# A change to a kernel

A Trainium2 kernel in raw Bass. Each change is traced through the code before it is run; then its result is given, and at the end why.

## The inputs

From the reference program:

~~~python
kernel_name = 'mk_seq_preln_d1_jaxref_r8_d5b1f8'
~~~

The reference program's inputs, by name, type and shape:

~~~text
L0_attn_x: float32 [4, 512, 128]
L0_attn_norm_in_w: float32 [128]
L0_attn_conv_w: float32 [128, 1, 4]
L0_attn_conv_b: float32 [128]
L0_attn_q_w: float32 [128, 1024]
L0_attn_k_w: float32 [128, 1024]
L0_attn_v_w: float32 [128, 1024]
L0_attn_out_w: float32 [1024, 128]
L0_attn_alpha_w: float32 [128, 1024]
L0_attn_alpha_b: float32 [1024]
L0_attn_beta_w: float32 [128, 16]
L0_attn_beta_b: float32 [16]
L0_attn_head_norm_w: float32 [16, 64]
L0_attn_u1_w: float32 [128, 64]
L0_attn_u1_b: float32 [64]
L0_attn_u2_w: float32 [64, 128]
L0_attn_u2_b: float32 [128]
L0_attn_ff_norm_w: float32 [128]
L0_attn_ff_w1: float32 [128, 512]
L0_attn_ff_w3: float32 [128, 512]
L0_attn_ff_w2: float32 [512, 128]
L0_ffn_wqkv: float32 [2, 128, 1536]
L0_ffn_q_scale: float32 [2, 64]
L0_ffn_k_scale: float32 [2, 64]
L0_ffn_wo: float32 [2, 512, 128]
L0_ffn_ln_g: float32 [2, 128]
L0_ffn_ln_b: float32 [2, 128]
L0_ffn_w1: float32 [2, 128, 682]
L0_ffn_b1: float32 [2, 682]
L0_ffn_w2: float32 [2, 341, 128]
L0_ffn_b2: float32 [2, 128]
~~~

## The kernel

This version passes the check below. Parts that the changes do not touch are left out, as marked.

~~~python
from contextlib import ExitStack
import numpy as np
import concourse.bass as bass
from concourse import mybir
F32 = mybir.dt.float32
ALU = mybir.AluOpType
ACT = mybir.ActivationFunctionType
AX = mybir.AxisListType
P = 128
B, T, D = 4, 512, 128
C = 128
NC = T // C
TOK = B * T
H, DK = 16, 64
HP = H // 2
LEVELS = 7
HALF = C // 2
KCONV = 4
R = 64
# ... lines 20 to 23 left out
        self.sem = ctx.enter_context(nc.semaphore(name))
        self.per = per
    def at(self, hp, b, k=None):
        k = self.per if k is None else k
        return hp * (B * self.per) + ((b + 1) * self.per + k)
def view(t, offset, dims, parts=P, part0=0):
    row = 1
    for s in t.shape[1:]:
        row *= s
    return bass.AP(tensor=t, offset=part0 * row + offset, ap=[[row, parts]] + [list(d) for d in dims])
def halves(t, offset, n, second, count, outer=None, parts=P, part0=0):
    dims = [[2 * n, count // (2 * n)], [1, n]] if n > 1 else [[2, count // 2]]
    return view(t, offset + (n if second else 0), ([outer] if outer else []) + dims, parts, part0)
def level_consts():
    j = np.arange(C)[:, None]
    masks = np.zeros((C, LEVELS, NC * HALF), np.float32)
    for l in range(LEVELS):
        n = 1 << l
        i = np.arange(HALF)[None, :]
# ... lines 43 to 46 left out
def stage_a(nc, io, keep, per_batch):
    with ExitStack() as ctx:
        sb = lambda n, s: ctx.enter_context(nc.sbuf_tensor("a_" + n, s, F32))
        ps = lambda n, s: ctx.enter_context(nc.psum_tensor("a_" + n, s, F32))
        sig = lambda n, per=1: Signal(ctx, nc, "a_" + n, per)
# ... lines 52 to 60 left out
        pX = ps("pX", [P, T]); pM = ps("pM", [P, T]); pV = ps("pV", [P, T]); pR = ps("pR", [P, T])
        pG = ps("pG", [P, T]); pU = ps("pU", [P, T]); pB = ps("pB", [P, NC * H])
# ... lines 63 to 82 left out
        def at(s, b, k=None):
            return s.at(0, 0, k) if isinstance(b, int) and b == 0 else b * s.per + (s.per + (k or s.per))
        def before(s, b, k=None):
# ... lines 86 to 94 left out
        def _(pe):
# ... lines 96 to 99 left out
            with pe.Fori(0, B) as b:
                pe.wait_ge(x_in, b * 16 + 16)
                pe.wait_ge(x_copied.sem, before(x_copied, b))
                for c in range(NC):
                    last = nc.tensor.transpose(pX[:, c * C:(c + 1) * C], xs[:, c, :], ident[:, :])
# ... lines 105 to 122 left out
                for c in range(NC):
                    last = nc.tensor.matmul(pB[:, c * H:(c + 1) * H], hs[:, c * C:(c + 1) * C], beta_w[:, :],
# ... lines 125 to 156 left out
        def _(dve):
# ... lines 158 to 162 left out
            with dve.Fori(0, B) as b:
                dve.wait_ge(mean_mm.sem, at(mean_mm, b))
                dve.wait_ge(x_copied.sem, at(x_copied, b))
                nc.vector.tensor_tensor(xm[:, :], xc[:, :], pM[:, :], ALU.subtract).then_inc(centred.sem, 1)
# ... lines 167 to 182 left out
                nc.vector.tensor_scalar(cv[:, :], hpad[:, 0:T], conv_w[:, 0:1], conv_b[:, 0:1],
                                        ALU.mult, ALU.add).then_inc(conv.sem, 1)
                for k in range(1, KCONV):
                    dve.wait_ge(conv.sem, at(conv, b, k))
                    nc.vector.scalar_tensor_tensor(out=cv[:, :], in0=hpad[:, k:k + T], scalar=conv_w[:, k:k + 1],
                                                   in1=cv[:, :], op0=ALU.mult, op1=ALU.add).then_inc(conv.sem, 1)
                dve.wait_ge(beta_mm.sem, at(beta_mm, b))
                dve.wait_ge(beta_done.sem, before(beta_done, b))
                nc.vector.tensor_tensor(bz[:, :, :], pB[:, :].rearrange("p (c h) -> p c h", c=NC),
                                        view(beta_b, 0, [[0, NC], [1, H]]), ALU.add).then_inc(beta_sum.sem, 1)
        @block.gpsimd
        def _(pool):
            pool.sem_inc(kept.sem, 3)
            with pool.Fori(0, B) as b:
                pool.wait_ge(x_copied.sem, at(x_copied, b))
                nc.gpsimd.tensor_copy(xT[:, b, :], xc[:, :]).then_inc(kept.sem, 1)
                pool.wait_ge(normed.sem, at(normed, b))
                nc.gpsimd.tensor_copy(xnT[:, b, :], xn[:, :]).then_inc(kept.sem, 1)
                pool.wait_ge(silu_h.sem, at(silu_h, b))
                nc.gpsimd.tensor_copy(hT[:, b, :], hs[:, :]).then_inc(kept.sem, 1)
def stage_b(nc, io, keep):
    with ExitStack() as ctx:
        sb = lambda n, s: ctx.enter_context(nc.sbuf_tensor("b_" + n, s, F32))
        ps = lambda n, s: ctx.enter_context(nc.psum_tensor("b_" + n, s, F32))
        sig = lambda n, per=1: Signal(ctx, nc, "b_" + n, per)
        ident, hT, beta, acc = keep["ident"], keep["hT"], keep["beta"], keep["acc"]
        wqka = sb("wqka", [P, 3, HP, P]); wv = sb("wv", [P, HP, P]); wo = sb("wo", [P, HP, D])
        hn = sb("hn", [P, HP]); ab = sb("ab", [P, HP])
        wc = sb("wc", [P, 3, P]); abc = sb("abc", [P, 1]); woc = sb("woc", [P, D])
        masks = sb("masks", [P, LEVELS, NC * HALF]); ident4 = sb("ident4", [P, NC * C]); sel = sb("sel", [P, 2])
        sqb = sb("sqb", [P, 2, T]); qs = sb("qs", [P, T]); kr = sb("kr", [P, T]); al = sb("al", [P, T])
        ka = sb("ka", [P, T])
        kq = [sb(f"kq{i}", [P, 2, T]) for i in range(2)]
        tot = sb("tot", [P, T]); totc = [sb(f"totc{i}", [P, NC]) for i in range(2)]
        nrm = sb("nrm", [P, 2, NC, 2]); nre = sb("nre", [P, 2, NC, 2])
        rn = [sb(f"rn{i}", [P, 2, NC, 2]) for i in range(2)]
        bk = sb("bk", [P, NC, 2]); bk2 = sb("bk2", [P, NC, 2 * DK])
        bv = [sb(f"bv{i}", [P, NC, 2, DK]) for i in range(2)]
        em = sb("em", [P, 2 * LEVELS + 4, T])
        yz = [None] + [sb(f"yz{l}", [P, 2, NC * C]) for l in range(1, LEVELS)]
# ... lines 223 to 234 stand in the diff
                 (wqka[:, 1], io["k_w"].rearrange("d (h n) -> d h n", h=HP)),
                 (wqka[:, 2], io["alpha_w"].rearrange("d (h n) -> d h n", h=HP)),
                 (wv[:, :, :], io["v_w"].rearrange("d (h n) -> d h n", h=HP)),
                 (wo[:, :, :], io["out_w"].rearrange("(h p) d -> p h d", p=P)),
                 (hn[:, :], io["head_norm_w"].rearrange("(a b) d -> (b d) a", b=2)),
                 (ab[:, :], io["alpha_b"].rearrange("(h p) -> p h", p=P)),
                 (masks[:, :, :], io["masks"]),
                 (sel[:, :], io["sel"])]
        with nc.Block() as block:
            @block.sync
            def _(sp):
                with nc.allow_non_contiguous_dma(reason="small per-channel vectors"):
                    for dst, src in loads:
                        sp.dma_start(dst, src).then_inc(weights_in, 16)
            @block.vector
            def _(dve):
                for t in [em, *tt, *mt]:
                    nc.vector.memset(t[:], 0.0)
                for c in range(NC):
                    nc.vector.tensor_copy(ident4[:, c * C:(c + 1) * C], ident[:, :])
                dve.wait_ge(weights_in, 16 * len(loads))
                nc.vector.tensor_tensor(wo[:, :, :], wo[:, :, :], view(hn, 0, [[1, HP], [0, D]]),
# ... lines 257 to 267 stand in the diff
                      o_mm, su_mm, yT_mm, out_mm)
        q_read, k_read, alpha_done, norm_sqrt = sig("q_read", 2), sig("k_read", 2), sig("alpha_done"), sig("norm_sqrt")
        u_copy, y_copy, kh_copy, rms_sqrt, yT_copy = (sig("u_copy", NC), sig("y_copy", 2 * (LEVELS - 1)), sig("kh_copy"),
                                                      sig("rms_sqrt"), sig("yT_copy"))
# ... lines 272 to 278 stand in the diff
                       o_done, s_done, y_sum, y_recip, acc_done)
        kr_up, tot_up, tT_start, mt_up, y_sq, y_norm = (sig("kr_up", LEVELS), sig("tot_up", LEVELS), sig("tT_start", 2),
                                                       sig("mt_up", 2 * LEVELS), sig("y_sq"), sig("y_norm"))
        pool_signals = (kr_up, tot_up, tT_start, mt_up, y_sq, y_norm)
        wc_ready = ctx.enter_context(nc.semaphore("b_wc_ready"))
        woc_ready = ctx.enter_context(nc.semaphore("b_woc_ready"))
        def tile(c):
            return slice(c * C, (c + 1) * C)
        def m_slot(l, h):
# ... lines 288 to 293 stand in the diff
            dims = [[2, T >> (l + 1)]] + ([[0, n_rep]] if n_rep > 1 else [])
            return view(t, off + (1 if second else 0), ([[0, outer]] if outer else []) + dims)
        block = ctx.enter_context(nc.Block())
        @block.tensor
        def _(pe):
            for s in pe_signals:
                pe.sem_inc(s.sem, s.per)
            def chain_x(hp, b, c):
                p = 1 - b % 2
                pe.wait_ge(s_done.sem, s_done.at(hp, b, 2 * c))
# ... lines 304 to 313 stand in the diff
                    pe.wait_ge(t_up.sem, t_up.at(hp, b - 1))
                    pe.wait_ge(bv_done.sem, bv_done.at(hp, b - 1))
                else:
                    pe.wait_ge(x_done.sem, x_done.at(hp, b, c))
                for h in range(2):
                    rhs = bv[p][:, 0, h, :] if c == 0 else xsb[:, h, :]
                    mm = nc.tensor.matmul(cu[:, h * DK:(h + 1) * DK], tt[p][:, h, 1, tile(c)], rhs,
                                          start=True, stop=True)
                mm.then_inc(u_mm.sem, 1)
            def chain_o(hp, b, c):
                p = 1 - b % 2
                pe.wait_ge(u_copy.sem, u_copy.at(hp, b, c + 1))
                if c == 0:
                    pe.wait_ge(mt_up.sem, mt_up.at(hp, b - 1))
# ... lines 328 to 342 stand in the diff
                if l == 0:
                    pe.wait_ge(kq_start.sem, kq_start.at(hp, b))
                else:
                    pe.wait_ge(kq_up.sem, kq_up.at(hp, b, l))
                    pe.wait_ge(kr_up.sem, kr_up.at(hp, b, l))
                for h in range(2):
                    if l == 0:
                        pe.wait_ge(diag_done.sem, diag_done.at(hp, b, h + 1))
                    else:
                        pe.wait_ge(lvl_done.sem, lvl_done.at(hp, b, 2 * (l - 1) + h + 1))
                    for c in range(NC):
                        mm = nc.tensor.matmul(
                            view(lv, h * 512 + c * HALF, [[NC * HALF, 2], [1, HALF]]), kr[rows(h), tile(c)],
# ... lines 356 to 384 stand in the diff
                if b == 0:
                    pe.wait_ge(wc_ready, hp * 2 + 2)
                pe.wait_ge(kh_copy.sem, kh_copy.at(hp, b - 1))
                nc.tensor.matmul(pj[:, :], wc[:, 0, :], hb, start=True, stop=True).then_inc(q_mm.sem, 1)
                pe.wait_ge(lvl_done.sem, lvl_done.at(hp, b - 1))
                nc.tensor.matmul(lv[:, 0, :], wc[:, 1, :], hb, start=True, stop=True).then_inc(k_mm.sem, 1)
                nc.tensor.matmul(lv[:, 1, :], wc[:, 2, :], hb, start=True, stop=True).then_inc(a_mm.sem, 1)
                chain_u(hp, b, 0)
                pe.wait_ge(q_read.sem, q_read.at(hp, b))
                for c in range(NC):
                    mm = nc.tensor.matmul(pj[:, tile(c)], hT[:, b, tile(c)], wv[:, hp, :], start=True, stop=True)
                mm.then_inc(v_mm.sem, 1)
                chain_o(hp, b, 0)
                pe.wait_ge(k_read.sem, k_read.at(hp, b))
                for i in range(2):
                    for c in range(NC):
                        mm = nc.tensor.matmul(lv[:, 0, (i * NC + c) * 2:(i * NC + c) * 2 + 2], sqb[:, i, tile(c)],
                                              sel[:, :], start=True, stop=True)
                mm.then_inc(ssq_mm.sem, 1)
                chain_x(hp, b, 1)
                pe.wait_ge(norm_steps.sem, norm_steps.at(hp, b))
                pe.wait_ge(alpha_done.sem, alpha_done.at(hp, b))
                for c in range(NC):
                    mm = nc.tensor.matmul(lv[:, 1, tile(c)], bk2[:, c, :], ident[:, :],
                                          start=True, stop=True)
                mm.then_inc(bb_mm.sem, 1)
                chain_u(hp, b, 1)
                chain_o(hp, b, 1)
                for h in range(2):
                    if h == 0:
                        pe.wait_ge(norm_sqrt.sem, norm_sqrt.at(hp, b))
                    else:
                        pe.wait_ge(kab_done.sem, kab_done.at(hp, b))
                    for c in range(NC):
                        mm = nc.tensor.matmul(lv[:, h, tile(c)], kr[rows(h), tile(c)], qs[rows(h), tile(c)],
# ... lines 420 to 424 left out
                for h in range(2):
                    pe.wait_ge(lvl_done.sem, lvl_done.at(hp, b, h + 1))
                    for c in range(NC):
                        mm = nc.tensor.transpose(wk[:, h, tile(c)], em[:, h, tile(c)], ident[:, :])
# ... lines 429 to 437 left out
                for l in range(2, LEVELS - 1):
# ... lines 439 to 441 left out
                    if l == 4:
                        pe.wait_ge(y_norm.sem, y_norm.at(hp, b))
                        pe.wait_ge(bv_done.sem, bv_done.at(hp, b))
                        for c in range(NC):
                            mm = nc.tensor.transpose(pj[:, tile(c)], yn[:, c, :], ident[:, :])
# ... lines 447 to 449 left out
                times_t(hp, b, LEVELS - 1)
                pe.wait_ge(kr_up.sem, kr_up.at(hp, b))
                pe.wait_ge(acc_done.sem, acc_done.at(hp, b))
                for c in range(NC):
                    mm = nc.tensor.transpose(pj[:, tile(c)], kr[:, tile(c)], ident[:, :])
                mm.then_inc(kh_mm.sem, 1)
                t_times(hp, b, LEVELS - 1)
            def project(hp, b):
                pe.wait_ge(yT_copy.sem, yT_copy.at(hp, b))
                if b <= 1:
                    pe.wait_ge(woc_ready, hp + 1 + b)
                nc.tensor.matmul(pj[:, :], woc[:, :], yT[:, :], start=True, stop=True).then_inc(out_mm.sem, 1)
            with pe.Fori(0, HP) as hp:
                for b in range(B):
                    step(hp, b)
            hp, b = HP, 0
            chain_u(hp, b, 0)
            chain_o(hp, b, 0)
            for c in range(1, NC):
                chain_x(hp, b, c)
                chain_u(hp, b, c)
                chain_o(hp, b, c)
            pe.wait_ge(y_norm.sem, y_norm.at(hp, b))
            for c in range(NC):
                mm = nc.tensor.transpose(pj[:, tile(c)], yn[:, c, :], ident[:, :])
            mm.then_inc(yT_mm.sem, 1)
            project(hp, b)
        @block.scalar
        def _(act):
            for s in act_signals:
                act.sem_inc(s.sem, s.per)
            def copy_u(hp, b, c):
                act.wait_ge(u_mm.sem, u_mm.at(hp, b, c + 1))
                act.wait_ge(o_mm.sem, o_mm.at(hp, b, c))
                nc.scalar.activation(us[:, :, :], cu[:, 0:P].rearrange("p (h d) -> p h d", h=2),
                                     ACT.Copy).then_inc(u_copy.sem, 1)
            def copy_y(hp, b, l):
                n = 1 << l
# ... lines 488 to 494 stand in the diff
                nc.scalar.activation(ysd[:, :], yss[:, :], ACT.Sqrt, bias=keep["rms_eps"][:, :],
                                     scale=1.0 / DK).then_inc(rms_sqrt.sem, 1)
            def copy_yT(hp, b):
                act.wait_ge(yT_mm.sem, yT_mm.at(hp, b))
                act.wait_ge(out_mm.sem, out_mm.at(hp, b - 1))
                nc.scalar.activation(yT[:, :], pj[:, :], ACT.Copy).then_inc(yT_copy.sem, 1)
            def step(hp, b):
                act.wait_ge(q_mm.sem, q_mm.at(hp, b))
                act.wait_ge(ssq_mm.sem, ssq_mm.at(hp, b - 1))
                nc.scalar.activation(sqb[:, 0, :], pj[:, :], ACT.Square).then_inc(q_read.sem, 1)
                act.wait_ge(kq_start.sem, kq_start.at(hp, b - 1))
                act.wait_ge(diag_mm.sem, diag_mm.at(hp, b - 1))
                nc.scalar.activation(qs[:, :], pj[:, :], ACT.Copy).then_inc(q_read.sem, 1)
                act.wait_ge(k_mm.sem, k_mm.at(hp, b))
                nc.scalar.activation(sqb[:, 1, :], lv[:, 0, :], ACT.Square).then_inc(k_read.sem, 1)
                act.wait_ge(kh_mm.sem, kh_mm.at(hp, b - 1))
                nc.scalar.activation(kr[:, :], lv[:, 0, :], ACT.Copy).then_inc(k_read.sem, 1)
                copy_u(hp, b, 0)
                act.wait_ge(a_mm.sem, a_mm.at(hp, b))
                act.wait_ge(kq_up.sem, kq_up.at(hp, b - 1))
                act.wait_ge(tot_up.sem, tot_up.at(hp, b - 1))
                nc.scalar.activation(al[:, :], lv[:, 1, :], ACT.Sigmoid, bias=abc[:, :]).then_inc(alpha_done.sem, 1)
                act.wait_ge(ssq_mm.sem, ssq_mm.at(hp, b))
                act.wait_ge(norm_steps.sem, norm_steps.at(hp, b - 1))
                nc.scalar.activation(nrm[:, :, :, :].rearrange("p i c h -> p (i c h)"), lv[:, 0, 0:4 * NC],
                                     ACT.Sqrt).then_inc(norm_sqrt.sem, 1)
                copy_u(hp, b, 1)
                copy_u(hp, b, 2)
                copy_y(hp, b, 1)
                copy_u(hp, b, 3)
                copy_y(hp, b, 2)
                rms(hp, b)
                copy_y(hp, b, 3)
                copy_y(hp, b, 4)
                copy_yT(hp, b)
                copy_y(hp, b, 5)
                copy_y(hp, b, 6)
                act.wait_ge(kh_mm.sem, kh_mm.at(hp, b))
                nc.scalar.activation(kh[b % 2][:, :, :], pj[:, :].rearrange("p (c d) -> p c d", c=NC),
                                     ACT.Copy).then_inc(kh_copy.sem, 1)
            with act.Fori(0, HP) as hp:
                for b in range(B):
                    step(hp, b)
            for c in range(NC):
                copy_u(HP, 0, c)
            rms(HP, 0)
            copy_yT(HP, 0)
        @block.vector
        def _(dve):
            for s in dve_signals:
                dve.sem_inc(s.sem, s.per)
            def take_o(hp, b, c):
                p = 1 - b % 2
# ... lines 548 to 554 stand in the diff
                dve.wait_ge(su_mm.sem, su_mm.at(hp, b, c + 1))
                if c == 0:
                    dve.wait_ge(o_mm.sem, o_mm.at(hp, b - 1))
                    dve.wait_ge(tot_up.sem, tot_up.at(hp, b - 1))
# ... lines 559 to 574 stand in the diff
                for h in range(2):
                    dve.wait_ge(lvl_mm.sem, lvl_mm.at(hp, b, 2 * l + h + 1))
                    if h == 0:
                        if l == 0:
                            dve.wait_ge(tr_mm.sem, tr_mm.at(hp, b - 1))
                            dve.wait_ge(tT_start.sem, tT_start.at(hp, b - 1))
                        else:
                            dve.wait_ge(y_mm.sem, y_mm.at(hp, b - 1, 2 * l))
                        if l < 2:
                            dve.wait_ge(mt_up.sem, mt_up.at(hp, b - 1))
                        else:
                            dve.wait_ge(mt_up.sem, mt_up.at(hp, b, 2 * l - 2))
                    nc.vector.tensor_tensor(
                        halves(em, (2 * l + h) * T, n, True, T, [(m_slot(l, h) - 2 * l - h) * T, 2]),
                        view(lv, h * 512, [[NC * HALF, 2], [n, T // 2 // n], [1, n]]), mask,
                        ALU.mult).then_inc(lvl_done.sem, 1)
            def grow_kq(hp, b, l):
                n, q = 1 << l, kq[b % 2]
                dve.wait_ge(lvl_mm.sem, lvl_mm.at(hp, b, 2 * l + 2))
                if l == 0:
                    dve.wait_ge(kq_start.sem, kq_start.at(hp, b))
                else:
                    dve.wait_ge(kq_up.sem, kq_up.at(hp, b, l))
                    dve.wait_ge(tot_up.sem, tot_up.at(hp, b, l))
                v = halves(q, 0, n, True, T, [T, 2])
                nc.vector.tensor_tensor(v, v, block_products(l, b % 2, False, 2, n), ALU.mult).then_inc(kq_up.sem, 1)
# ... lines 601 to 615 stand in the diff
                nc.vector.tensor_reduce(yss[:, :], ysq[:, :, :, :].rearrange("p c h d -> p (c h) d"), AX.X,
                                        ALU.add).then_inc(y_sum.sem, 1)
            def invert_y(hp, b):
                dve.wait_ge(rms_sqrt.sem, rms_sqrt.at(hp, b))
                dve.wait_ge(y_norm.sem, y_norm.at(hp, b - 1))
                nc.vector.reciprocal(yr[:, :], ysd[:, :]).then_inc(y_recip.sem, 1)
            def add_out(hp, b):
                dve.wait_ge(out_mm.sem, out_mm.at(hp, b))
                a = acc[:, (b - 1) % B, :]
                nc.vector.tensor_tensor(a, a, pj[:, :], ALU.add).then_inc(acc_done.sem, 1)
            def step(hp, b):
                q = kq[b % 2]
                take_s(hp, b, 0)
                take_o(hp, b, 0)
                take_x(hp, b, 1)
                r = rn[b % 2]
                dve.wait_ge(norm_sqrt.sem, norm_sqrt.at(hp, b))
                nc.vector.tensor_scalar(nre[:], nrm[:], RMS_EPS, None, ALU.add).then_inc(norm_steps.sem, 1)
                dve.wait_ge(norm_steps.sem, norm_steps.at(hp, b, 1))
                nc.vector.reciprocal(r[:], nre[:]).then_inc(norm_steps.sem, 1)
                dve.wait_ge(norm_steps.sem, norm_steps.at(hp, b, 2))
                nc.vector.tensor_tensor(bk[:, :, :], beta[:, b, :, bass.ds(hp * 2, 2)], r[:, 1], ALU.mult).then_inc(norm_steps.sem, 1)
                dve.wait_ge(norm_steps.sem, norm_steps.at(hp, b, 3))
                dve.wait_ge(bb_mm.sem, bb_mm.at(hp, b - 1))
                nc.vector.tensor_tensor(
                    bk2[:, :, :].rearrange("p c (h d) -> p (c h) d", h=2), view(bk, 0, [[1, 2 * NC], [0, DK]]),
                    view(r, 2 * NC, [[1, 2 * NC], [0, DK]]), ALU.mult).then_inc(norm_steps.sem, 1)
                dve.wait_ge(v_mm.sem, v_mm.at(hp, b))
                nc.vector.tensor_tensor(
                    bv[b % 2][:, :, :, :].rearrange("p c h d -> p (c h) d"),
                    pj[:, :].rearrange("p (c d) -> p c d", d=DK), view(bk, 0, [[1, 2 * NC], [0, DK]]),
                    ALU.mult).then_inc(bv_done.sem, 1)
                dve.wait_ge(bb_mm.sem, bb_mm.at(hp, b))
                dve.wait_ge(alpha_done.sem, alpha_done.at(hp, b))
                nc.vector.tensor_tensor(ka[:, :], lv[:, 1, :], al[:, :], ALU.mult).then_inc(kab_done.sem, 1)
# ... lines 651 to 657 left out
                for h in range(2):
                    dve.wait_ge(diag_mm.sem, diag_mm.at(hp, b, h + 1))
                    nc.vector.tensor_tensor(mt[b % 2][:, h, :], lv[:, h, :], ident4[:, :],
# ... lines 661 to 664 left out
                for h in range(2):
                    dve.wait_ge(tr_mm.sem, tr_mm.at(hp, b, h + 1))
                    nc.vector.tensor_tensor(tt[b % 2][:, h, 0, :], ident4[:, :], wk[:, h, :],
                                            ALU.subtract).then_inc(t_start.sem, 1)
# ... lines 669 to 677 left out
                for l in range(2, LEVELS - 1):
# ... lines 679 to 687 left out
                take_t(hp, b, LEVELS - 1)
# ... lines 689 to 701 left out
        def _(pool):
# ... lines 703 to 705 left out
            def add_m(hp, b, l):
                n, m = 1 << l, mt[b % 2]
                for h in range(2):
# ... lines 709 to 711 left out
                    v = halves(m, h * T, n, True, T)
                    nc.gpsimd.tensor_tensor(v, v, halves(em, m_slot(l, h) * T, n, True, T),
                                            ALU.add).then_inc(mt_up.sem, 1)
            def grow_kr(hp, b, l):
# ... lines 716 to 723 left out
                v = halves(kr, 0, n, False, T)
# ... lines 725 to 727 left out
                out = view(tot, tot_at[l + 1], [[1, T >> (l + 1)]]) if l < LEVELS - 1 else totc[b % 2][:, :]
# ... lines 729 to 731 left out
            def square_y(hp, b):
                pool.wait_ge(o_done.sem, o_done.at(hp, b))
                pool.wait_ge(y_sum.sem, y_sum.at(hp, b - 1))
                nc.gpsimd.tensor_tensor(ysq[:], yt[:], yt[:], ALU.mult).then_inc(y_sq.sem, 1)
            def norm_y(hp, b):
                pool.wait_ge(y_recip.sem, y_recip.at(hp, b))
                pool.wait_ge(yT_mm.sem, yT_mm.at(hp, b - 1))
                nc.gpsimd.tensor_tensor(yn[:, :, :].rearrange("p c (h d) -> p (c h) d", h=2),
                                        yt[:, :, :, :].rearrange("p c h d -> p (c h) d"),
                                        view(yr, 0, [[1, 2 * NC], [0, DK]]), ALU.mult).then_inc(y_norm.sem, 1)
            def step(hp, b):
# ... lines 743 to 748 left out
                for h in range(2):
                    pool.wait_ge(lvl_done.sem, lvl_done.at(hp, b, h + 1))
                    nc.gpsimd.tensor_tensor(tt[b % 2][:, h, 1, :], ident4[:, :], em[:, h, :],
                                            ALU.subtract).then_inc(tT_start.sem, 1)
# ... lines 753 to 767 left out
                if b == 0:
                    pool.wait_ge(out_mm.sem, out_mm.at(hp, b))
                    nc.gpsimd.tensor_copy(woc[:, :], wo[:, hp, :]).then_inc(woc_ready, 1)
# ... lines 771 to 777 left out
def stage_c(nc, io, keep):
    with ExitStack() as ctx:
        sb = lambda n, s: ctx.enter_context(nc.sbuf_tensor("c_" + n, s, F32))
        ps = lambda n, s: ctx.enter_context(nc.psum_tensor("c_" + n, s, F32))
        sig = lambda n, per=1: Signal(ctx, nc, "c_" + n, per)
        at = loop_at
        xT, xnT, gateT, acc, mean_w = (keep[k] for k in ("xT", "xnT", "gateT", "acc", "mean_w"))
# ... lines 785 to 789 left out
        pM = ps("pM", [P, T]); p1 = ps("p1", [P, 2, T]); p3 = ps("p3", [P, 2, T]); pO = ps("pO", [P, T]); pV = ps("pV", [P, T])
# ... lines 791 to 808 left out
        def _(pool):
            for s in (gated, kept):
                pool.sem_inc(s.sem, s.per)
            with pool.Fori(0, B) as b:
                pool.wait_ge(y_sum.sem, at(y_sum, b, 0))
                nc.gpsimd.tensor_tensor(tg[:, :], acc[:, b, :], gateT[:, b, :], ALU.mult).then_inc(gated.sem, 1)
# ... lines 815 to 863 left out
        def _(dve):
# ... lines 865 to 867 left out
            with dve.Fori(0, B) as b:
                dve.wait_ge(gated.sem, at(gated, b))
                nc.vector.tensor_tensor(y1[:, :], tg[:, :], xnT[:, b, :], ALU.add).then_inc(y_sum.sem, 1)
# ... lines 871 to 884 left out
                nc.vector.tensor_tensor(y3[:, :], y1[:, :], pO[:, :], ALU.add).then_inc(y_ff.sem, 1)
                dve.wait_ge(y_ff.sem, at(y_ff, b))
                dve.wait_ge(kept.sem, at(kept, b, 0))
                nc.vector.tensor_tensor(x2[:, :], y3[:, :], xT[:, b, :], ALU.add).then_inc(x_sum.sem, 1)
                dve.wait_ge(mean_mm.sem, at(mean_mm, b))
                dve.wait_ge(x_sum.sem, at(x_sum, b))
                nc.vector.tensor_tensor(xm[:, :], x2[:, :], pM[:, :], ALU.subtract).then_inc(centred.sem, 1)
# ... lines 892 to 904 left out
def rotary_tables():
# ... lines 906 to 919 left out
    def lay(a):
        return np.ascontiguousarray(a.reshape(NC, C, 2, DK).transpose(1, 0, 2, 3)).astype(np.float32)
    return lay(pack(cos, False)), lay(pack(sin, True))
def attention_mask():
    i = np.arange(C)[:, None] + C
    j = np.arange(2 * C)[None, :]
# ... lines 926 to 928 left out
def stage_d(nc, io, keep, out):
    with ExitStack() as ctx:
        nm_ = "d_"
        sb = lambda n, s: ctx.enter_context(nc.sbuf_tensor(nm_ + n, s, F32))
        ps = lambda n, s: ctx.enter_context(nc.psum_tensor(nm_ + n, s, F32))
        signals = {"pe": [], "act": [], "dve": [], "pool": [], "sp": []}
        def sig(by, n, per=1):
            s = Signal(ctx, nc, nm_ + n, per)
            signals[by].append(s)
            return s
# ... lines 939 to 941 left out
        mask = sb("mask", [P, 2 * C]); tcos = sb("tcos", [P, NC, 2, DK]); tsin = sb("tsin", [P, NC, 2, DK])
        sc = sb("sc", [P, 2, DK])
        xb = sb("xb", [P, T]); hs = sb("hs", [P, T]); sq = sb("sq", [P, 2, INNER]); ssq = sb("ssq", [P, 16])
        nrm = sb("nrm", [P, 16]); nmx = sb("nmx", [P, 16]); rn = sb("rn", [P, 16])
        qn = sb("qn", [P, 2, AH, DK]); qc = sb("qc", [P, 2, AH, DK]); qx = sb("qx", [P, 2, AH, DK]); qr = sb("qr", [P, 2 * INNER])
        vs = sb("vs", [P, NC, INNER]); qT = sb("qT", [P, AP2, C]); kT = sb("kT", [P, AP2, T])
        sm = sb("sm", [P, AH, 2 * C]); mx = sb("mx", [P, AH]); ex = sb("ex", [P, AH, 2 * C]); den = sb("den", [P, AH])
        rd = sb("rd", [P, AH]); pT = sb("pT", [P, AH, 2 * C]); o = sb("o", [P, INNER]); oT = sb("oT", [P, AP2, T])
        x1 = sb("x1", [P, T]); xm = sb("xm", [P, T]); sq1 = sb("sq1", [P, T]); sd = sb("sd", [P, T]); rs = sb("rs", [P, T])
        hn = sb("hn", [P, T]); hf = sb("hf", [P, T]); gl = sb("gl", [P, T]); hm = sb("hm", [P, 2, T]); xo = sb("xo", [P, T])
        pqk = ps("pqk", [P, 2, 512]); pv = ps("pv", [P, 512]); psm = ps("psm", [P, 4, 512]); po = ps("po", [P, 512])
# ... lines 953 to 972 left out
        x_sum, centred, r_var, normed, scaled, mid, x_done, total = (
            sig("dve", "x_sum"), sig("dve", "centred"), sig("dve", "r_var"), sig("dve", "normed"), sig("dve", "scaled"),
            sig("dve", "mid", 3), sig("dve", "x_done"), sig("dve", "total"))
        x_out = sig("sp", "x_out")
        def tile(c):
            return slice(c * C, (c + 1) * C)
# ... lines 979 to 985 left out
        def run_layer(layer):
            last_layer = layer == LAYERS - 1
            def at(s, b, k=None):
                return b * s.per + (layer * B * s.per + s.per + (s.per if k is None else k))
# ... lines 990 to 1018 left out
            with nc.Block() as block:
                @block.gpsimd
                def _(pool):
                    credit(pool, "pool", layer)
                    with pool.Fori(0, B) as b:
                        pool.wait_ge(x_sum.sem, at(x_sum, b, 0))
                        nc.gpsimd.tensor_copy(xb[:, :], xdT[:, b, :]).then_inc(kept.sem, 1)
                        for c in range(NC):
                            pool.wait_ge(q_norm.sem, at(q_norm, b, c + 1))
                            pool.wait_ge(q_rot.sem, at(q_rot, b, c))
                            nc.gpsimd.tensor_tensor(qc[:, :, :, :], qn[:, :, :, :],
                                                    view(tcos, c * 2 * DK, [[DK, 2], [0, AH], [1, DK]]), ALU.mult).then_inc(cos_done.sem, 1)
                @block.tensor
                def _(pe):
                    credit(pe, "pe", layer)
                    with pe.Fori(0, B) as b:
                        pe.wait_ge(shifted.sem, at(shifted, b))
                        for c in range(NC):
# ... lines 1037 to 1043 left out
                            if c == 0:
                                pe.wait_ge(x_done.sem, at(x_done, b, 0))
# ... lines 1046 to 1055 left out
                            lo = 0 if c else C
# ... lines 1057 to 1062 left out
                            for m in range(AP2):
                                for e in range(2):
                                    r = slice(e * DK, e * DK + DK)
                                    mm = nc.tensor.matmul(psm[:, e * 2 + m // 2, (m % 2) * 256 + lo:(m % 2) * 256 + 256], qT[r, m, :],
                                                          kT[r, m, (c - 1) * C + lo:(c + 1) * C], start=True, stop=True)
                            mm.then_inc(s_mm.sem, 1)
                            pe.wait_ge(exped.sem, at(exped, b, c + 1))
                            for hd in range(AH):
                                for w in range(1 if c == 0 else 0, 2):
                                    mm = nc.tensor.transpose(psm[:, hd // 2, (hd % 2) * 256 + w * C:(hd % 2) * 256 + w * C + C],
                                                             ex[:, hd, w * C:(w + 1) * C], ident[:, :])
# ... lines 1074 to 1081 left out
                            for hd in range(AH):
                                for w in range(1 if c == 0 else 0, 2):
                                    mm = nc.tensor.matmul(po[:, hd * DK:(hd + 1) * DK], pT[:, hd, w * C:(w + 1) * C],
# ... lines 1085 to 1114 left out
                def _(act):
                    credit(act, "act", layer)
                    with act.Fori(0, B) as b:
                        for c in range(NC):
# ... lines 1119 to 1135 left out
                            lo = 0 if c else C
# ... lines 1137 to 1163 left out
                def _(dve):
                    credit(dve, "dve", layer)
                    with dve.Fori(0, B) as b:
# ... lines 1167 to 1169 left out
                        for c in range(NC):
                            dve.wait_ge(squared.sem, at(squared, b, 2 * c + 2))
                            dve.wait_ge(norm_sqrt.sem, at(norm_sqrt, b, c))
                            nc.vector.tensor_reduce(ssq[:, :], sq[:, :, :].rearrange("p i (h d) -> p (i h) d", d=DK), AX.X, ALU.add).then_inc(q_sum.sem, 1)
# ... lines 1174 to 1176 left out
                            nc.vector.reciprocal(rn[:, :], nmx[:, :]).then_inc(norm_steps.sem, 1)
# ... lines 1178 to 1180 left out
                            nc.vector.tensor_tensor(qn[:, :, :, :].rearrange("p i h d -> p (i h) d"),
                                                    pqk[:, :, :].rearrange("p i (h d) -> p (i h) d", d=DK),
                                                    view(rn, 0, [[1, 16], [0, DK]]), ALU.mult).then_inc(q_norm.sem, 1)
                            dve.wait_ge(q_norm.sem, at(q_norm, b, c + 1))
                            for d in range(2):
                                nc.vector.tensor_tensor(qx[:, :, :, d * 32:d * 32 + 32], qn[:, :, :, 32 - d * 32:64 - d * 32],
                                                        view(tsin, c * 2 * DK + d * 32, [[DK, 2], [0, AH], [1, 32]]), ALU.mult).then_inc(rot.sem, 1)
# ... lines 1188 to 1190 left out
                            nc.vector.tensor_tensor(qr[:, :], qc[:, :, :, :].rearrange("p i h d -> p (i h d)"),
                                                    qx[:, :, :, :].rearrange("p i h d -> p (i h d)"), ALU.add).then_inc(q_rot.sem, 1)
                            dve.wait_ge(qkT_mm.sem, at(qkT_mm, b, c + 1))
                            nc.vector.tensor_copy(kT[:, :, tile(c)], pqk[:, 1, :].rearrange("p (m t) -> p m t", m=AP2)).then_inc(kT_copy.sem, 1)
                            lo = 0 if c else C
                            dve.wait_ge(s_mm.sem, at(s_mm, b, c + 1))
                            dve.wait_ge(exped.sem, at(exped, b, c))
                            nc.vector.tensor_tensor(sm[:, :, lo:], psm[:, :, :].rearrange("p e (m j) -> p (e m) j", m=2)[:, :, lo:],
                                                    view(mask, lo, [[0, AH], [1, 2 * C - lo]]), ALU.add).then_inc(masked.sem, 1)
# ... lines 1200 to 1210 left out
                            for e in range(2):
                                ins = nc.vector.tensor_tensor(
                                    view(o, e * DK, [[2 * DK, AP2], [1, DK]]), view(po, e * 4 * DK, [[DK, AP2], [1, DK]]),
                                    view(rd, e * 4, [[1, AP2], [0, DK]]), ALU.mult)
# ... lines 1215 to 1217 left out
                        nc.vector.tensor_tensor(x1[:, :], xb[:, :], psm[:, 0, :], ALU.add).then_inc(x_sum.sem, 1)
# ... lines 1219 to 1226 left out
                        nc.vector.tensor_tensor(xm[:, :], hf[:, :], psm[:, 1, :], ALU.subtract).then_inc(centred.sem, 1)
# ... lines 1228 to 1234 left out
                        nc.vector.tensor_scalar(hn[:, :], rs[:, :], lg[:, 0:1], lb[:, 0:1], ALU.mult, ALU.add).then_inc(scaled.sem, 1)
                        for m in range(3):
# ... lines 1237 to 1240 left out
                            nc.vector.scalar_tensor_tensor(out=hm[0:n, m % 2, :], in0=pqk[0:n, 0, :], scalar=b1[0:n, 0, m:m + 1],
                                                           in1=gl[0:n, :], op0=ALU.add, op1=ALU.mult).then_inc(mid.sem, 1)
# ... lines 1243 to 1246 left out
                        nc.vector.scalar_tensor_tensor(out=xnew, in0=pv[:, :], scalar=b2[:, 0:1], in1=x1[:, :],
                                                       op0=ALU.add, op1=ALU.add).then_inc(x_done.sem, 1)
                        if last_layer:
                            dve.wait_ge(x_done.sem, at(x_done, b))
                            nc.vector.tensor_tensor(xo[:, :], xo[:, :], x2T[:, b, :], ALU.add).then_inc(total.sem, 1)
# ... lines 1252 to 1265 left out
def build(nc, io, outs):
    with ExitStack() as ctx:
        sb = lambda n, s: ctx.enter_context(nc.sbuf_tensor(n, s, F32))
        keep = dict(ident=sb("ident", [P, P]), mean_w=sb("mean_w", [P, P]), xT=sb("xT", [P, B, T]),
                    xnT=sb("xnT", [P, B, T]), hT=sb("hT", [P, B, T]), gateT=sb("gateT", [P, B, T]),
                    acc=sb("acc", [P, B, T]), beta=sb("beta", [P, B, NC, H]),
# ... lines 1272 to 1309 left out
~~~

## The check

Each version is built for the chip and then run in the instruction-level simulator with its race detector on. The run must end, and the outputs must be finite and agree with the reference within bounds. A version can fail by a data race, a semaphore race, a deadlock, NaN or inf, wrong values, a read of memory that it has not written, or a refusal by the build. The simulator fills memory that was never written with NaN and refuses most reads of bytes that still belong to an earlier tile.

## Change 1, to the kernel above

~~~diff
--- before.py
+++ after.py
@@ -223,12 +223,12 @@
         tt = [sb(f"tt{i}", [P, 2, 2, NC * C]) for i in range(2)]
         mt = [sb(f"mt{i}", [P, 2, NC * C]) for i in range(2)]
         kh = [sb(f"kh{i}", [P, NC, P]) for i in range(2)]
-        st = sb("st", [P, DK]); xsb = sb("xsb", [P, 2, DK]); us = sb("us", [P, 2, DK])
+        st = sb("st", [P, 2 * DK]); xsb = sb("xsb", [P, 2, DK]); us = sb("us", [P, 2, DK])
         yt = sb("yt", [P, NC, 2, DK]); ysq = sb("ysq", [P, NC, 2, DK]); yss = sb("yss", [P, NC * 2])
         ysd = sb("ysd", [P, NC * 2]); yr = sb("yr", [P, NC * 2]); yn = sb("yn", [P, NC, 2 * DK])
         yT = sb("yT", [P, T])
-        pj = ps("pj", [P, 512]); lv = ps("lv", [P, 2, 512]); wk = ps("wk", [P, 2, 512])
-        cx = ps("cx", [P, 2, 512]); cu = ps("cu", [P, 512])
+        pj = ps("pj", [P, 512]); lv = ps("lv", [P, 2, 512]); wk = ps("wk", [P, 3, 512])
+        cx = ps("cx", [P, 512]); cu = ps("cu", [P, 512])
         weights_in = ctx.enter_context(nc.semaphore("b_weights_in"))
         scaled_wo = ctx.enter_context(nc.semaphore("b_scaled_wo"))
         loads = [(wqka[:, 0], io["q_w"].rearrange("d (h n) -> d h n", h=HP)),
@@ -257,11 +257,13 @@
                                         ALU.mult).then_inc(scaled_wo, 1)
             @block.gpsimd
             def _(pool):
-                for t in [*yz[1:], *kq, *bv, *kh, *rn, *totc, woc, acc]:
+                for t in [*yz[1:], *kq, *bv, *kh, *rn, *totc, woc, acc, st]:
                     nc.gpsimd.memset(t[:], 0.0)
+        def z_step(l, h, transposed=1):
+            return 4 * (l - 1) + (2 * h + transposed + 1 if l < LEVELS - 1 else h + 1)
         q_mm, k_mm, a_mm, v_mm, ssq_mm, bb_mm = (sig(n) for n in ("q_mm", "k_mm", "a_mm", "v_mm", "ssq_mm", "bb_mm"))
         diag_mm, lvl_mm, tr_mm = sig("diag_mm", 2), sig("lvl_mm", 2 * LEVELS), sig("tr_mm", 2)
-        y_mm, z_mm = sig("y_mm", 2 * (LEVELS - 1)), sig("z_mm", 2 * (LEVELS - 1))
+        y_mm, z_mm = sig("y_mm", 2 * (LEVELS - 1)), sig("z_mm", z_step(LEVELS - 1, 1))
         kh_mm, x_mm, u_mm, o_mm, su_mm = sig("kh_mm"), sig("x_mm", NC - 1), sig("u_mm", NC), sig("o_mm", NC), sig("su_mm", NC - 1)
         yT_mm, out_mm = sig("yT_mm"), sig("out_mm")
         pe_signals = (q_mm, k_mm, a_mm, v_mm, ssq_mm, bb_mm, diag_mm, lvl_mm, tr_mm, y_mm, z_mm, kh_mm, x_mm, u_mm,
@@ -272,7 +274,7 @@
         act_signals = (q_read, k_read, alpha_done, norm_sqrt, u_copy, y_copy, kh_copy, rms_sqrt, yT_copy)
         norm_steps, bv_done, kab_done, kq_start = sig("norm_steps", 4), sig("bv_done"), sig("kab_done"), sig("kq_start", 2)
         diag_done, lvl_done, kq_up = sig("diag_done", 2), sig("lvl_done", 2 * LEVELS), sig("kq_up", LEVELS)
-        t_start, t_up, x_done, o_done, s_done = (sig("t_start", 2), sig("t_up", 2 * (LEVELS - 1)), sig("x_done", NC - 1),
+        t_start, t_up, x_done, o_done, s_done = (sig("t_start", 2), sig("t_up", z_step(LEVELS - 1, 1)), sig("x_done", NC - 1),
                                                  sig("o_done", NC), sig("s_done", 2 * (NC - 1)))
         y_sum, y_recip, acc_done = sig("y_sum"), sig("y_recip"), sig("acc_done")
         dve_signals = (norm_steps, bv_done, kab_done, kq_start, diag_done, lvl_done, kq_up, t_start, t_up, x_done,
@@ -288,6 +290,8 @@
             return 2 * LEVELS + 2 * (l % 2) + h
         def rows(h):
             return slice(h * DK, (h + 1) * DK)
+        def zt_bank(l, h):
+            return h if l == LEVELS - 1 else 2 * h
         tot_at = [None] + [T - (T >> (l - 1)) for l in range(1, LEVELS)]
         def block_products(l, par, second, outer, n_rep):
             t, off = (al, 0) if l == 0 else (tot, tot_at[l])
@@ -304,10 +308,7 @@
                 pe.wait_ge(o_done.sem, o_done.at(hp, b, c))
                 if c == 1:
                     pe.wait_ge(kq_up.sem, kq_up.at(hp, b - 1))
-                for h in range(2):
-                    mm = nc.tensor.matmul(cx[:, h, 0:DK], kq[p][rows(h), 0, tile(c)], st[rows(h), :],
-                                          start=True, stop=True)
-                mm.then_inc(x_mm.sem, 1)
+                nc.tensor.matmul(cx[:, 0:P], kq[p][:, 0, tile(c)], st[:, :], start=True, stop=True).then_inc(x_mm.sem, 1)
             def chain_u(hp, b, c):
                 p = 1 - b % 2
                 if c == 0:
@@ -328,15 +329,13 @@
                     pe.wait_ge(kh_copy.sem, kh_copy.at(hp, b - 1))
                     pe.wait_ge(o_done.sem, o_done.at(hp, b - 1))
                 if c > 0:
-                    for h in range(2):
-                        nc.tensor.matmul(cx[:, h, DK:2 * DK], kq[p][rows(h), 1, tile(c)], st[rows(h), :],
-                                         start=True, stop=False)
+                    nc.tensor.matmul(cx[:, P:2 * P], kq[p][:, 1, tile(c)], st[:, :], start=True, stop=False)
                 if c < NC - 1:
                     nc.tensor.matmul(cu[:, P:2 * P], kh[p][:, c, :], us[:, :, :], start=True,
                                      stop=True).then_inc(su_mm.sem, 1)
                 for h in range(2):
-                    mm = nc.tensor.matmul(cx[:, h, DK:2 * DK], mt[p][:, h, tile(c)], us[:, h, :],
-                                          start=(c == 0), stop=True)
+                    mm = nc.tensor.matmul(cx[:, P + h * DK:P + (h + 1) * DK], mt[p][:, h, tile(c)], us[:, h, :],
+                                          start=(c == 0), stop=(c == 0 or h == 1))
                 mm.then_inc(o_mm.sem, 1)
             def level(hp, b, l):
                 n, q = 1 << l, kq[b % 2]
@@ -356,29 +355,34 @@
                             halves(q, c * C, n, True, C, [T, 2], DK, h * DK), start=True, stop=True)
                     mm.then_inc(lvl_mm.sem, 1)
             def times_t(hp, b, l):
-                n, t = 1 << l, tt[b % 2]
+                t = tt[b % 2]
                 for h in range(2):
                     pe.wait_ge(lvl_done.sem, lvl_done.at(hp, b, 2 * l + h + 1))
                     if l == 1:
                         pe.wait_ge(t_start.sem, t_start.at(hp, b, h + 1))
                         pe.wait_ge(tT_start.sem, tT_start.at(hp, b, h + 1))
                     else:
-                        pe.wait_ge(t_up.sem, t_up.at(hp, b, 2 * (l - 2) + h + 1))
+                        pe.wait_ge(t_up.sem, t_up.at(hp, b, z_step(l - 1, h, 1 - h)))
                     for c in range(NC):
-                        mm = nc.tensor.matmul(
-                            wk[:, h, c * HALF:(c + 1) * HALF], em[:, 2 * l + h, tile(c)],
-                            halves(t, h * 2 * T + c * C, n, False, C), start=True, stop=True)
+                        mm = nc.tensor.matmul(wk[:, h, tile(c)], em[:, 2 * l + h, tile(c)], t[:, h, 0, tile(c)],
+                                              start=True, stop=True)
                     mm.then_inc(y_mm.sem, 1)
             def t_times(hp, b, l):
-                n, t = 1 << l, tt[b % 2]
+                t = tt[b % 2]
                 for h in range(2):
                     pe.wait_ge(y_copy.sem, y_copy.at(hp, b, 2 * (l - 1) + h + 1))
+                    if l > 1 and h == (0 if l < LEVELS - 1 else 1):
+                        pe.wait_ge(t_up.sem, t_up.at(hp, b, z_step(l - 1, 1)))
+                    if l < LEVELS - 1:
+                        for c in range(NC):
+                            mm = nc.tensor.matmul(wk[:, 2 - h, tile(c)], t[:, h, 1, tile(c)], yz[l][:, h, tile(c)],
+                                                  start=True, stop=True)
+                        mm.then_inc(z_mm.sem, 1)
+                        if h == 1:
+                            pe.wait_ge(t_up.sem, t_up.at(hp, b, z_step(l, 0, 0)))
                     for c in range(NC):
-                        if l < LEVELS - 1:
-                            nc.tensor.matmul(wk[:, h, c * HALF:(c + 1) * HALF], t[:, h, 1, tile(c)],
-                                             halves(yz[l], h * T + c * C, n, False, C), start=True, stop=True)
-                        mm = nc.tensor.matmul(wk[:, h, (NC + c) * HALF:(NC + c + 1) * HALF], yz[l][:, h, tile(c)],
-                                              halves(t, (h * 2 + 1) * T + c * C, n, True, C), start=True, stop=True)
+                        mm = nc.tensor.matmul(wk[:, zt_bank(l, h), tile(c)], yz[l][:, h, tile(c)], t[:, h, 1, tile(c)],
+                                              start=True, stop=True)
                     mm.then_inc(z_mm.sem, 1)
             def step(hp, b):
                 hb = hT[:, b, :]
@@ -488,7 +492,7 @@
                 for h in range(2):
                     act.wait_ge(y_mm.sem, y_mm.at(hp, b, 2 * (l - 1) + h + 1))
                     nc.scalar.activation(halves(yz[l], h * T, n, False, T),
-                                         view(wk, h * 512, [[n, T // 2 // n], [1, n]]),
+                                         halves(wk, h * 512, n, False, T),
                                          ACT.Copy).then_inc(y_copy.sem, 1)
             def rms(hp, b):
                 act.wait_ge(y_sum.sem, y_sum.at(hp, b))
@@ -548,7 +552,7 @@
                 dve.wait_ge(o_mm.sem, o_mm.at(hp, b, c + 1))
                 if c == 0:
                     dve.wait_ge(y_norm.sem, y_norm.at(hp, b - 1))
-                nc.vector.tensor_tensor(yt[:, c], cx[:, :, DK:2 * DK],
+                nc.vector.tensor_tensor(yt[:, c], cx[:, P:2 * P].rearrange("p (h d) -> p h d", h=2),
                                         view(rn[p], c * 2, [[1, 2], [0, DK]]), ALU.mult).then_inc(o_done.sem, 1)
             def take_s(hp, b, c):
                 p = 1 - b % 2
@@ -559,16 +563,16 @@
                 for h in range(2):
                     add = cu[rows(h), P + h * DK:P + (h + 1) * DK]
                     if c == 0:
-                        nc.vector.tensor_copy(st[rows(h), :], add).then_inc(s_done.sem, 1)
+                        nc.vector.tensor_copy(st[rows(h), rows(h)], add).then_inc(s_done.sem, 1)
                     else:
-                        nc.vector.scalar_tensor_tensor(out=st[rows(h), :], in0=st[rows(h), :],
+                        nc.vector.scalar_tensor_tensor(out=st[rows(h), rows(h)], in0=st[rows(h), rows(h)],
                                                        scalar=totc[p][rows(h), c:c + 1], in1=add,
                                                        op0=ALU.mult, op1=ALU.add).then_inc(s_done.sem, 1)
             def take_x(hp, b, c):
                 p = 1 - b % 2
                 dve.wait_ge(x_mm.sem, x_mm.at(hp, b, c))
                 dve.wait_ge(u_mm.sem, u_mm.at(hp, b, c))
-                nc.vector.tensor_tensor(xsb[:, :, :], bv[p][:, c], cx[:, :, 0:DK], ALU.subtract).then_inc(x_done.sem, 1)
+                nc.vector.tensor_tensor(xsb[:, :, :], bv[p][:, c], cx[:, 0:P].rearrange("p (h d) -> p h d", h=2), ALU.subtract).then_inc(x_done.sem, 1)
             def take_level(hp, b, l):
                 n = 1 << l
                 mask = view(masks, l * NC * HALF, [[0, 2], [n, T // 2 // n], [1, n]])
@@ -601,15 +605,12 @@
             def take_t(hp, b, l):
                 n, t = 1 << l, tt[b % 2]
                 for h in range(2):
-                    dve.wait_ge(z_mm.sem, z_mm.at(hp, b, 2 * (l - 1) + h + 1))
-                    if l < LEVELS - 1:
-                        dims = [[T + n, 2], [2 * n, T // 2 // n], [1, n]]
-                        v = view(t, h * 2 * T, dims)
-                        z = view(wk, h * 512, [[T // 2, 2], [n, T // 2 // n], [1, n]])
-                    else:
-                        v = halves(t, (h * 2 + 1) * T, n, True, T)
-                        z = view(wk, h * 512 + T // 2, [[n, T // 2 // n], [1, n]])
-                    nc.vector.tensor_tensor(v, v, z, ALU.subtract).then_inc(t_up.sem, 1)
+                    for transposed in range(0 if l < LEVELS - 1 else 1, 2):
+                        dve.wait_ge(z_mm.sem, z_mm.at(hp, b, z_step(l, h, transposed)))
+                        bank = zt_bank(l, h) if transposed else 2 - h
+                        v = halves(t, (h * 2 + transposed) * T, n, bool(transposed), T)
+                        z = halves(wk, bank * 512, n, bool(transposed), T)
+                        nc.vector.tensor_tensor(v, v, z, ALU.subtract).then_inc(t_up.sem, 1)
             def sum_y(hp, b):
                 dve.wait_ge(y_sq.sem, y_sq.at(hp, b))
                 dve.wait_ge(rms_sqrt.sem, rms_sqrt.at(hp, b - 1))
~~~

### Trace

1. The diff, in order.
 - `st` becomes [P,128], `wk` has 3 banks and `cx` has 1.
 - Pool memset of `st`; new `z_step`; `z_mm` and `t_up` take the count `z_step(6, 1)`.
 - New `zt_bank`.
 - `chain_x` becomes one K=128 matmul into `cx[:, 0:P]`.
 - `chain_o` puts both heads in `cx[:, P:2P]` with new start/stop flags.
 - `times_t` and `t_times` write full columns, with new waits and banks.
 - `copy_y`, `take_o`, `take_s`, `take_x` and `take_t` get new views and indices.

2. PSUM space. After: `pj` 1, `lv` 2, `wk` 3, `cx` 1, `cu` 1, which is 8 banks of 2 KiB. Before it was 1+2+2+2+1 = 8. `st` grows by 256 bytes per partition, so no space sum is needed.

3. Is every byte of `st` defined before the K=128 read? The pool memset in the setup `nc.Block()` zeroes all 128 columns. `take_s` writes only `st[rows(h), rows(h)]`: partitions 0-63 with columns 0-63, and partitions 64-127 with columns 64-127. The off-diagonal blocks stay zero. The product of `kq[p][:, 0, tile(c)]` with `st` then gives head 0 in columns 0-63 and head 1 in 64-127. `kq` is memset as well, so the first trip meets no NaN. Source, scalar and destination partitions still match. The values agree with the two K=64 products.

4. Can `take_s` overwrite `st` under a read? In `chain_o(c)`, c=1 or 2, the `st` matmul is issued before the `su_mm` matmul, and `take_s(c)` waits `su_mm.at(hp, b, c + 1)`. The Trainium skill's TensorE page says MATMULs complete in program order. At c=3 there is no `su_mm`, but `take_s(0)` of the next step waits all of `o_mm.at(hp, b - 1)`. The reads are finished in both cases.

5. `cx` in one bank. `chain_x(1)` waits `o_done` count 1, so `take_o(0)` has left the bank. `chain_u(1)` waits `x_done` count 1 before `chain_o(1)` is issued, so `take_x` has left it. `chain_o(0)` waits `o_done.at(hp, b - 1)`. For c=3 the same pair stands at count 3. TensorE and VectorE never touch the bank together.

6. Accumulation flags. The Trainium skill's PSUM page says a start clears the written bits of the whole bank over the quadrants written. At c=0, head 0 and head 1 both start; head 1's start clears head 0's bits, but head 0 has no further addend. At c=1 the start writes columns 128-255, the next matmul goes to `cu`, and then head 0 adds to 128-191 and head 1 to 192-255 with start=False. The bits are still set in both. The x columns whose bits were cleared are already consumed. Stop comes only at head 1, the last matmul of the group in that bank; on the chip, stop has no effect.

7. Counts. For l=1..5, `z_step` gives 4(l-1)+1..4, so 1..20; for l=6 it gives 21 and 22. `t_times` increments 4 per level for five levels, then 2: 22. `take_t` loops over two heads and two forms, then over two heads with one form: 22. Both agree with the declared count, and the `.at(hp, b - 1)` targets follow.

8. First trip, l=1, tracking `wk`.
 - `times_t` puts Y0 in bank 0 and Y1 in bank 1, after `t_start`, whose producer read that bank.
 - h=0: after `y_copy` 1, Z0 goes to bank 2 (`z_mm` 1) and ZT0 to bank 0 (`z_mm` 2), whose Y0 is copied.
 - h=1: after `y_copy` 2, Z1 goes to bank 1 (3). Then the wait `t_up` 1 shows Z0 was read from bank 2, and ZT1 goes to bank 2 (4).
 - `take_t` reads banks 2, 0, 1, 2 at counts 1, 2, 3, 4. `2 - h` and `zt_bank` give these same numbers.

9. Middle trip, l=3. `times_t` h=0 waits `z_step(2, 0, 1)` = 6: bank 0 is read and `t[:, 0, 0]` was updated at 5. h=1 waits `z_step(2, 1, 0)` = 7: bank 1 is read and `t[:, 1, 0]` updated. `t_times` h=0 waits 8, so bank 2 is free and both `t[:, h, 1]` are updated. The alternation `1 - h` matches the banks exactly.

10. Last trip, l=6. Y0 waits 18 and Y1 waits 19. ZT0 goes to bank 0, using `t[:, 0, 1]` updated at 18. h=1 waits `z_step(5, 1)` = 20 before ZT1 goes to bank 1, where Y1 has been copied. `take_t` reads `zt_bank` = h at 21 and 22. Bank 2 is first reused at l=1 of the next step, after the PE already saw 20. Banks 0 and 1 are reused by the transposes after `chain_u` waited the full `t_up.at(hp, b - 1)`.

11. Does `take_t` overwrite `t` under a PE read? Count 1 writes `t[:, 0, 0]`, last read by Y0, while Z0 and ZT0 read `t[:, 0, 1]`. That is written at count 2, after both. Head 1 repeats this at 3 and 4. DVE's own reads of earlier updates are ordered through `t_up`, the PE wait and `z_mm`.

12. Column views. `halves(wk, bank * 512, n, ...)` uses wk's row of 1536 elements. At n=2 the dims are [4,128],[1,2]; at n=64 they are [128,4],[1,64]; both stay in 512 columns. Y's first-half columns equal the old packed ones, and copies go to the same first halves of `yz`. Z uses first halves, ZT second halves, like the old operands. `take_o` and `take_x` split 128 columns into [2,64], matching the other operands.

13. Can the wait inside `t_times` deadlock? It needs `take_t(l)`'s first subtract, which needs only `z_mm` count 4(l-1)+1, already issued. A cycle needs DVE to wait, before `take_t(l)`, for a PE product issued after `t_times(l)`. The lines that place `level`, `take_level` and `add_out` in the loops are left out. The printed part shows no such cycle: `yT_mm`'s transposes at l=4 wait only on `y_norm` and `bv_done`.

14. Forecast: it passes. The riskiest new access is ZT1 into bank 2 straight after Z0 used it; `pe.wait_ge(t_up.sem, t_up.at(hp, b, z_step(l, 0, 0)))` closes it. The residual risk is a cycle through the omitted DVE order, with the simulator's view of the shared accumulation group behind it.

Verdict before the run: it passes the check (chance of passing: 86 in 100).

### Result

The version passed the check.

## Why change 1 passed

A near version failed with a data race:

~~~text
RaceCondition: Single-core race (core 0)
WRITE(b_st) without proper synchronization with prior op READ(b_st) which is PE instruction #81, but this WRITE is only synchronized with PE instructions through #80.
Prior Instruction I-504 :  PE Matmult out=[dt.float32@b_cx_set+128:[[512, 128], [1, 64]]] in=[dt.float32@b_st_set:[[128, 128], [1, 64]], dt.float32@b_kq1_set+640:[[1024, 128], [1, 128]]] start_tensor_calc=True stop_tensor_calc=False tile_size=(128, 128) tile_position=(0, 0) 
[cut]
~~~

From that version to this one:

~~~diff
--- before.py
+++ after.py
@@ -329,13 +329,12 @@
                     pe.wait_ge(kh_copy.sem, kh_copy.at(hp, b - 1))
                     pe.wait_ge(o_done.sem, o_done.at(hp, b - 1))
+                if c > 0:
+                    nc.tensor.matmul(cx[:, P:2 * P], kq[p][:, 1, tile(c)], st[:, :], start=True, stop=False)
                 if c < NC - 1:
                     nc.tensor.matmul(cu[:, P:2 * P], kh[p][:, c, :], us[:, :, :], start=True,
                                      stop=True).then_inc(su_mm.sem, 1)
                 for h in range(2):
-                    if c > 0:
-                        nc.tensor.matmul(cx[:, P + h * DK:P + (h + 1) * DK], kq[p][:, 1, tile(c)], st[:, rows(h)],
-                                         start=True, stop=False)
                     mm = nc.tensor.matmul(cx[:, P + h * DK:P + (h + 1) * DK], mt[p][:, h, tile(c)], us[:, h, :],
-                                          start=(c == 0), stop=True)
+                                          start=(c == 0), stop=(c == 0 or h == 1))
                 mm.then_inc(o_mm.sem, 1)
             def level(hp, b, l):
~~~

The place most easily broken is the read of `st` in `chain_o`. For c = 1 and 2, `take_s` overwrites the diagonal blocks of `st` after waiting `su_mm.at(hp, b, c + 1)`. This version issues the matmul that reads `st[:, :]` before the matmul that carries `.then_inc(su_mm.sem, 1)`. The Trainium skill's TensorE page says MATMULs start and complete in program order, so that increment also covers the read.

The near version read `st[:, rows(h)]` inside the `for h` loop, after the `su_mm` matmul. Its message shows PE #81 reading `b_st` into `b_cx` at 128 from `b_kq1` at 640 = 512 + 128, which is c = 1, head 0. The write was synchronized only through #80, likely the `su_mm` matmul issued just before. `o_mm`, which does follow the read, is not what `take_s(1)` waits on. The deciding rule comes from the code, the page and the message: the signalling matmul must not precede the last read of `st`.

With the read moved up, both heads share one start over columns 128 to 255, and each later matmul adds with `start=False` for c > 0. The intervening matmul goes to `cu`, so no start clears the `cx` bits between them.

On a chip. No chip run of this version is shown, and a pass in the simulator leaves that open.

The trace in hindsight. The forecast was right. Step 4 decided it: the `st` matmul "is issued before the `su_mm` matmul", exactly the order that the near version lacked. Step 6 closed the flags that moved with it. Recounted: 8 banks before and after, 22 counts for `z_mm` and `t_up`, waits 6, 7 and 8 at l = 3, and 18, 19 and 20 at l = 6. Step 14 named ZT1 in bank 2 as the riskiest access; the near version broke at `st` instead. Step 13 rested on left-out lines for the order on VectorE; the pass settles its deadlock doubt for the simulated run, and likewise step 14's doubt about the simulator's view of the shared accumulation group.

To carry over. When matmuls are merged or moved around one whose semaphore frees an operand for overwriting, check that every read of that operand is issued no later than the signalling matmul, and that no start in the same bank falls between a partial sum and its addends.
